# A change to a kernel

A Trainium2 kernel in Tile for eight cores. Each change is traced through the code before it is run; then its result is given, and at the end why.

## The inputs

From the reference program:

~~~python
kernel_name = 'mk_adaln_ffn_d1_seqx_r4_5651e8'
_drawn_inputs = setup_float32
def setup_float32(seed: int=0):
    np.random.seed(seed)
    _w = jnp.asarray
    def _rec_inputs():
        import jax
        import jax.numpy as jnp
        _rk = jax.random.key(0)
        x = 7.22e-05 + 1 * jax.random.normal(jax.random.fold_in(_rk, 1), (8, 512, 256), jnp.float32)
        _lenS = 512 - jax.random.randint(jax.random.fold_in(_rk, 7), (8,), 0, max(1, 512 // 4) + 1, jnp.int32)
        _lenS2 = 512 - jax.random.randint(jax.random.fold_in(_rk, 8), (8,), 0, max(1, 512 // 4) + 1, jnp.int32)
        cond_2048 = 0.997298 + 0.498944 * jax.random.normal(jax.random.fold_in(_rk, 11), (8, 512), jnp.float32)
        return (x, cond_2048)
    x, cond_2048 = _rec_inputs()
    def _L0_cond_setup():
        import jax, jax.numpy as jnp
        import numpy as np
        EPS_IN = 1e-05
        EPS_DM = 1e-08
        def _dcoef(weight, style):
            return jax.lax.rsqrt(jnp.einsum('oi,bi->bo', jnp.square(weight), jnp.square(style)) + EPS_DM)
        key = jax.random.key(0)
        ks = jax.random.split(key, 7)
        B, S, H = (8, 256, 256)
        lim = 1.0 / np.sqrt(H)
        u = lambda k, shp: jax.random.uniform(k, shp, jnp.float32, -lim, lim)
        return {'x': jax.random.normal(ks[0], (B, S, H), jnp.float32), 'q_weight': u(ks[1], (H, H)), 'k_weight': u(ks[2], (H, H)), 'v_weight': u(ks[3], (H, H)), 'w_weight': u(ks[4], (H, H)), 'u_weight': u(ks[5], (H, H)), 'styles': jax.random.normal(ks[6], (B, 2 * H), jnp.float32) * 0.5 + 1.0, 'num_heads': 16}
    _L0_cond_all = _L0_cond_setup()
    _L0_cond_in = {k: v for k, v in _L0_cond_all.items() if k in ('q_weight', 'k_weight', 'v_weight', 'w_weight', 'u_weight')}
    del _L0_cond_all
    def _L0_ffn_setup():
        import jax, jax.numpy as jnp
        import numpy as np
        INT8_MAX = 127.0
        def _absmax_scale(x, axes):
            amax = jnp.max(jnp.abs(x), axis=axes, keepdims=True)
            return jnp.maximum(amax, 1e-12) / INT8_MAX
        key = jax.random.key(0)
        k1, k2 = jax.random.split(key)
        lhs = jax.random.normal(k1, (4, 2048, 256), dtype=jnp.float32)
        rhs = jax.random.normal(k2, (256, 256), dtype=jnp.float32)
        return {'lhs': lhs, 'rhs': rhs}
    _L0_ffn_all = _L0_ffn_setup()
    _L0_ffn_in = {k: v for k, v in _L0_ffn_all.items() if k in ('rhs',)}
    del _L0_ffn_all
    return {'x': x, 'cond_2048': cond_2048, 'L0_cond_q_weight': _L0_cond_in['q_weight'], 'L0_cond_k_weight': _L0_cond_in['k_weight'], 'L0_cond_v_weight': _L0_cond_in['v_weight'], 'L0_cond_w_weight': _L0_cond_in['w_weight'], 'L0_cond_u_weight': _L0_cond_in['u_weight'], 'L0_ffn_rhs': _L0_ffn_in['rhs']}
def setup_float32(seed=0):
    import zlib
    import numpy as np
    out = dict(_drawn_inputs(seed))
    spreads = {}
    factors = {}
    for name, (base, spread) in spreads.items():
        noise = np.random.default_rng([zlib.crc32(name.encode()), seed]).standard_normal(out[name].shape)
        drawn = base * np.exp(spread * noise) if base else spread * noise
        out[name] = jnp.asarray(drawn.astype(out[name].dtype))
    for name, factor in factors.items():
        out[name] = (out[name] * factor).astype(out[name].dtype)
    return out
def setup_inputs():
    return {k: jnp.asarray(v).astype(jnp.bfloat16) for k, v in setup_float32(0).items()}
~~~

## The kernel

This version passes the check below.

~~~python
from concourse import bass, mybir
from concourse.libnrt import (
    PhysicalAddress,
    get_dma_mask_from_physical,
    logical_to_physical_core_id,
)
BF = mybir.dt.bfloat16
F16 = mybir.dt.float16
F32 = mybir.dt.float32
I32 = mybir.dt.int32
ACT = mybir.ActivationFunctionType
ALU = mybir.AluOpType
AX = mybir.AxisListType
ENG = mybir.EngineType
GROUP = [list(range(8))]
SAFE = 64.0
def input_shard_spec():
    ranks = ("core_a", "core_b", "hbm")
    return {"x": (ranks, None, None), "cond_2048": (ranks, None)}
def _core0_of(arm):
    first = arm.logical - arm.logical % 8
    return logical_to_physical_core_id(first, arm.node_id_4, trn_type="TRN2")
def kernel(tc, ins, outs):
    nc = tc.nc
    V, S, T, G = nc.vector, nc.scalar, nc.tensor, nc.gpsimd
    x_in, cond = ins["x"], ins["cond_2048"]
    out = outs[0]
    with (
        tc.sbuf_pool(name="sb", bufs=1) as sb,
        tc.tile_pool(name="work", bufs=2) as wk,
        tc.tile_pool(name="ps", bufs=2, space=bass.MemoryType.PSUM) as ps,
    ):
        every = sb.tile([128, 8, 4, 256], BF, name="every")
        o_all = sb.tile([128, 4, 256], BF, name="o_all")
        with tc.collective(replica_groups=GROUP, shared_outs=[every[:]], sems=4) as cc:
            with tc.manual_schedule():
                _compute(tc, ins, sb, wk, ps, o_all)
            _deliver(tc, cc, every, o_all, out)
def _deliver(tc, cc, every, o_all, out):
    nc = tc.nc
    out_v = out.rearrange("r (p j) n -> p r j n", j=4)
    for arm in tc.SwitchCoreId([ENG.Pool, ENG.SP], n=256):
        rank = arm.logical % 8
        dst = _core0_of(arm)
        for j in range(4):
            recv = cc.sems[j]
            if rank == 0:
                if j == 0:
                    cc.wait_entry_barrier(synchronizes=[every[:]])
                nc.sync.dma_start(out=out_v[:, 0, j, :], in_=o_all[:, j, :])
                inc = 0
                for r in range(1, 8):
                    src = logical_to_physical_core_id(arm.logical + r, arm.node_id_4, trn_type="TRN2")
                    inc += bin(get_dma_mask_from_physical(src, dst)).count("1")
                cc.wait_inc(recv, inc, acquire=[every[:, :, j, :]])
                nc.sync.dma_start(out=out_v[:, 1:8, j, :], in_=every[:, 1:8, j, :])
            else:
                pa = PhysicalAddress.from_phys(dst, node_id=arm.node_id_4)
                cc.remote_dma(
                    every[:, rank, j, :], o_all[:, j, :], remote_sem=recv, pid=pa.pnc,
                    routing_id=pa.rid, dma_engine_mask=get_dma_mask_from_physical(int(arm) % 128, dst),
                )
def _compute(tc, ins, sb, wk, ps, o_all):
    nc = tc.nc
    V, S, T, G = nc.vector, nc.scalar, nc.tensor, nc.gpsimd
    x_in, cond = ins["x"], ins["cond_2048"]
    def bank(shape, dt, name, tag="m"):
        return ps.tile(shape, dt, name=name, tag=tag, bufs={"s": 3, "pvsm": 1, "m": 1}[tag])
    x = sb.tile([128, 4, 256], BF, name="x")
    sB = sb.tile([128, 512], BF, name="sB")
    x_v = x_in[0].rearrange("(p j) h -> p j h", j=4)
    w = {n: sb.tile([128, 2, 256], BF, name="w_" + n) for n in "qkvwu"}
    rhs = sb.tile([128, 2, 256], BF, name="rhs")
    def load_w(eng, n):
        eng.dma_start(out=w[n][:], in_=ins["L0_cond_%s_weight" % n].rearrange("(c p) h -> p c h", p=128))
    nc.sync.dma_start(out=x[:, 0:2, :], in_=x_v[:, 0:2, :])
    nc.scalar.dma_start(out=sB[:], in_=cond[0, :].partition_broadcast(128))
    load_w(nc.scalar, "q")
    load_w(nc.sync, "k")
    nc.sync.dma_start(out=x[:, 2:4, :], in_=x_v[:, 2:4, :])
    for n in "vwu":
        load_w(nc.sync, n)
    nc.sync.dma_start(out=rhs[:], in_=ins["L0_ffn_rhs"].rearrange("(c p) n -> p c n", p=128))
    S.preload_act_table_set("natural_log_exp_and_others")
    zero = sb.tile([128, 512], BF, name="zero")
    V.memset(zero[:], 0.0)
    ident = sb.tile([128, 128], BF, name="ident")
    G.affine_select(
        out=ident[:], in_=zero[:, 0:128], compare_op=ALU.not_equal, fill=1.0, base=0,
        pattern=[[-1, 128]], channel_multiplier=1,
    )
    ones = sb.tile([128, 2, 32], BF, name="ones")
    V.memset(ones[:], 0.0)
    V.memset(ones[:, 0, 0:16], 1.0)
    V.memset(ones[:, 1, 16:32], 1.0)
    e5 = sb.tile([128, 1], F32, name="e5")
    V.memset(e5[:], 1e-5)
    e8 = sb.tile([128, 1], F32, name="e8")
    V.memset(e8[:], 1e-8)
    wqk = sb.tile([128, 2, 2, 512], BF, name="wqk")
    wqk2 = sb.tile([128, 2, 2, 512], BF, name="wqk2")
    vaug = sb.tile([128, 4, 512], BF, name="vaug")
    V.memset(wqk[:], 0.0)
    G.memset(wqk2[:], 0.0)
    kone = sb.tile([128, 1], F32, name="kone")
    V.memset(kone[:], 0.0)
    blk = sb.tile([128, 32], BF, name="blk")
    V.memset(blk[:], 1.0)
    G.memset(vaug[:], 0.0)
    identh = sb.tile([128, 128], F16, name="identh")
    onerow = sb.tile([128, 128], F32, name="onerow")
    def late_constants():
        for j in range(4):
            G.affine_select(
                out=kone[:], in_=kone[:], compare_op=ALU.not_equal, fill=1.0,
                base=-(32 * j + 16), pattern=[[0, 1]], channel_multiplier=1,
            )
        G.affine_select(out=blk[:], in_=blk[:], compare_op=ALU.is_ge, fill=0.0, base=0, pattern=[[-32, 32]], channel_multiplier=1)
        G.affine_select(out=blk[:], in_=blk[:], compare_op=ALU.is_ge, fill=0.0, base=15, pattern=[[32, 32]], channel_multiplier=-1)
        G.tensor_copy(identh[:], ident[:])
        G.memset(onerow[:], 1.0)
    late_constants()
    def spin(n, cols=512):
        wp = bank([128, 512], F32, "wp", "pvsm")
        for _ in range(n):
            T.matmul(wp[:, 0:cols], zero[:, 0:128], zero[:, 0:cols])
    spin(7)
    scol_p = bank([128, 4], F32, "scol_p")
    for i in range(4):
        T.matmul(scol_p[:, i : i + 1], sB[0:1, i * 128 : (i + 1) * 128], ones[0:1, 0, 0:1])
    scol = sb.tile([128, 4], F32, name="scol")
    scol2 = sb.tile([128, 2], BF, name="scol2")
    S.copy(scol[:], scol_p[:])
    S.activation(scol2[:], scol_p[:, 0:2], ACT.Square)
    xs = sb.tile([128, 4, 256], BF, name="xs")
    st = sb.tile([128, 4, 6], F32, name="st")
    mv = sb.tile([128, 4, 2], F32, name="mv")
    rstd = sb.tile([128, 4], F32, name="rstd")
    xn = sb.tile([128, 4, 256], BF, name="xn")
    xT = sb.tile([128, 2, 512], BF, name="xT")
    def stats(j):
        V.tensor_tensor(xs[:, j, :], x[:, j, :], sB[:, 0:256], ALU.mult)
        V.bn_stats(st[:, j, :], xs[:, j, :])
    def aggregate(h):
        for j in (2 * h, 2 * h + 1):
            V.bn_aggr(mv[:, j, :], st[:, j, :])
    def root(h):
        s = slice(2 * h, 2 * h + 2)
        S.activation(rstd[:, s], mv[:, s, 1], ACT.Ln, bias=e5[:])
        S.activation(rstd[:, s], rstd[:, s], ACT.Exp, scale=-0.5)
    def scale_x(j):
        V.tensor_scalar(xn[:, j, :], xs[:, j, :], mv[:, j, 0:1], rstd[:, j : j + 1], ALU.subtract, ALU.mult)
    stats(0)
    stats(1)
    aggregate(0)
    def spread(ap, e):
        return ap.rearrange("p c (o j e d) -> p (c o) j e d", o=2, j=4, e=2)[:, :, :, e, :]
    def slots(ap, e):
        return ap.rearrange("p c (o e j s) -> p (c o) e j s", o=2, e=2, j=4)[:, :, e, :, 0:16]
    def flip_w(src, name, tag="m"):
        p_ = bank([128, 2, 256], BF, name, tag)
        for oc in range(2):
            for c in range(2):
                T.transpose(p_[:, c, oc * 128 : (oc + 1) * 128], src[:, oc, c * 128 : (c + 1) * 128], ident[:])
        return p_
    wt = {}
    for i, nm in ((1, "k"), (0, "q")):
        wt[i] = flip_w(w[nm], "wqk_p", "s")
    dqk = sb.tile([128, 4, 2], F32, name="dqk")
    def demod_qk(gs):
        d_p = bank([128, 4, 2], F32, "d_p")
        for g in gs:
            for i in range(2):
                for c in range(2):
                    T.matmul(
                        d_p[:, g, i : i + 1], wqk2[:, i, c, g * 128 : (g + 1) * 128],
                        scol2[:, c : c + 1], start=(c == 0), stop=(c == 1),
                    )
        gs = slice(gs[0], gs[-1] + 1)
        return d_p[:, gs, :], dqk[:, gs, :]
    def copy_q(e):
        S.copy(slots(wqk[:, 0], e), spread(wt[0][:], e))
    def square_q(e):
        S.activation(slots(wqk2[:, 0], e), spread(wt[0][:], e), ACT.Square)
    def square_k(e):
        V.tensor_tensor(slots(wqk2[:, 1], e), slots(wqk[:, 1], e), slots(wqk[:, 1], e), ALU.mult)
    for e in range(2):
        V.tensor_copy(slots(wqk[:, 1], e), spread(wt[1][:], e))
    root(0)
    scale_x(0)
    scale_x(1)
    copy_q(0)
    square_q(0)
    copy_q(1)
    square_k(0)
    square_k(1)
    spin(4, 256)
    xt_p = bank([128, 2, 1024], BF, "xt_p", "s")
    for i in range(2):
        for c in range(2):
            T.transpose(xt_p[:, c, i * 128 : (i + 1) * 128], xn[:, i, c * 128 : (c + 1) * 128], ident[:])
    d0, dq0 = demod_qk([0])
    S.activation(dq0, d0, ACT.Ln, bias=e8[:])
    V.tensor_copy(xT[:, 0, 0:256], xt_p[:, 0, 0:256])
    S.copy(xT[:, 1, 0:256], xt_p[:, 1, 0:256])
    S.activation(dq0, dq0, ACT.Exp, scale=-0.5)
    square_q(1)
    spin(4, 256)
    stats(2)
    qkT = sb.tile([128, 2, 4, 512], BF, name="qkT")
    qT, kT = qkT[:, 0], qkT[:, 1]
    def project(g, h, tag="m"):
        ts = slice(h * 256, h * 256 + 256)
        p_ = bank([128, 2, 256], F32, "qk_p", tag)
        for i in range(2):
            for c in range(2):
                T.matmul(p_[:, i, :], wqk[:, i, c, g * 128 : (g + 1) * 128], xT[:, c, ts], start=(c == 0), stop=(c == 1))
        V.tensor_tensor(qkT[:, :, g, ts], p_[:], dqk[:, g, :].unsqueeze(2).to_broadcast([128, 2, 256]), ALU.mult)
    def project_first():
        ts = slice(0, 256)
        for i in (1, 0):
            p_ = bank([128, 256], F32, "qk_p", "s")
            for c in range(2):
                T.matmul(p_[:], wqk[:, i, c, 0:128], xT[:, c, ts], start=(c == 0), stop=(c == 1))
            if i:
                V.tensor_scalar(kT[:, 0, ts], p_[:], dqk[:, 0, 1:2], None, ALU.mult)
            else:
                S.activation(qT[:, 0, ts], p_[:], ACT.Copy, scale=dqk[:, 0, 0:1])
    wvT = sb.tile([128, 2, 256], BF, name="wvT")
    def project_v(h, tag="m"):
        v_p = bank([128, 2, 256], F32, "v_p", tag)
        for k2 in range(2):
            for c in range(2):
                kt = h * 2 + k2
                T.matmul(v_p[:, k2, :], xT[:, c, kt * 128 : (kt + 1) * 128], wvT[:, c, :], start=(c == 0), stop=(c == 1))
        for e in range(2):
            src = v_p[:].rearrange("p c (o j e d) -> p (c o) j e d", o=2, j=4, e=2)[:, :, :, e, :]
            dst = vaug[:, h * 2 : h * 2 + 2, :].rearrange("p c (o e j s) -> p (c o) e j s", o=2, e=2, j=4)
            V.tensor_copy(dst[:, :, e, :, e * 16 : e * 16 + 16], src)
    def score(s_ap, u, j, kt):
        oc, q0, nq, e = u[:4]
        r = slice(32 * j, 32 * j + 32)
        T.matmul(s_ap, kT[r, oc * 2 + e, kt * 128 : (kt + 1) * 128], qT[r, oc * 2 + e, q0 : q0 + nq])
    def qk(us):
        nq, kts = us[0][2], us[0][4]
        tiles = [bank([128, 2, len(kts), nq], F32, "s_p", "s") for _ in us]
        fill(us, tiles)
        return tiles
    def fill(us, tiles):
        for k, kt in enumerate(us[0][4]):
            for u, s_p in zip(us, tiles):
                for j2 in range(2):
                    score(s_p[:, j2, k, :], u, u[5] * 2 + j2, kt)
    def expo(s_p, u):
        pt = wk.tile([128, 2, len(u[4]), u[2]], BF, name="pt", bufs=10)
        S.activation(pt[:], s_p[:], ACT.Exp, scale=0.25)
        return pt
    acc = {}
    def weigh(u, pts, pvsm=None):
        oc, q0, nq, e, kts, _ = u
        if pvsm is None:
            if (oc, q0) not in acc:
                acc[oc, q0] = bank([128, 2, nq], F32, "pvsm", "pvsm")
            pvsm = acc[oc, q0]
        for k, kt in enumerate(kts):
            first, last = e == 0 and kt == 0, e == 1 and kt == 3
            for part in range(2):
                for j in range(4):
                    r = slice(32 * j, 32 * j + 32)
                    c0 = (oc * 2 + e) * 128 + 32 * j
                    lhs = ones[:, e, :] if part else vaug[:, kt, c0 : c0 + 32]
                    T.matmul(
                        pvsm[r, part, :], lhs, pts[j // 2][:, j % 2, k, :], start=first and part == 0, stop=last,
                        tile_position=(0, 32 * j), skip_group_check=True,
                    )
    def keep(u, n):
        pvsm = acc[u[0], u[1]]
        for _ in range(n):
            for j in range(4):
                T.matmul(
                    pvsm[32 * j : 32 * j + 32, 1, :], ones[:, 0, :], zero[:, 0 : u[2]], start=False, stop=False,
                    tile_position=(0, 32 * j), skip_group_check=True,
                )
    ats = {}
    rec = {}
    def unload(oc, q0):
        pvsm = acc.pop((oc, q0))
        nq = pvsm.shape[2]
        rec[oc, q0] = sb.tile([128, 2, nq], F32, name="r%d_%d" % (oc, q0))
        V.tensor_copy(rec[oc, q0][:], pvsm[:])
    def invert(oc, q0, lo):
        r_ = rec[oc, q0][:, 1, lo : lo + 128]
        V.reciprocal(r_, r_)
    def normalise(oc, q0):
        r_ = rec[oc, q0]
        at = sb.tile([128, r_.shape[2]], BF, name="at%d_%d" % (oc, q0))
        V.scalar_tensor_tensor(at[:], r_[:, 0, :], cvec[:, oc : oc + 1], r_[:, 1, :], ALU.mult, ALU.mult)
        ats[oc, q0] = at
    def normalise_last(oc, q0):
        pvsm = acc.pop((oc, q0))
        r_ = sb.tile([128, 128], F32, name="rl")
        at = sb.tile([128, 128], BF, name="at%d_%d" % (oc, q0))
        S.activation(r_[:], pvsm[:, 1, :], ACT.Ln)
        S.activation(r_[:], r_[:], ACT.Exp, scale=-1.0)
        V.scalar_tensor_tensor(at[:], pvsm[:, 0, :], cvec[:, oc : oc + 1], r_[:], ALU.mult, ALU.mult)
        ats[oc, q0] = at
    d2 = sb.tile([128, 6], F32, name="d2")
    cvec = sb.tile([128, 2], F32, name="cvec")
    wvT2 = sb.tile([128, 2, 256], BF, name="wvT2")
    wsc = {n: sb.tile([128, 2, 256], BF, name="wsc" + n) for n in "wu"}
    wwT = sb.tile([128, 2, 256], BF, name="wwT")
    wuT = sb.tile([128, 2, 256], BF, name="wuT")
    M = sb.tile([128, 2, 256], BF, name="M")
    ws = {}
    def square_v():
        V.tensor_tensor(wvT2[:], wvT[:], wvT[:], ALU.mult)
    def style_w(n):
        ws[n] = sb.tile([128, 2, 256], F32, name="ws" + n)
        for oc in range(2):
            G.tensor_tensor(ws[n][:, oc, :], w[n][:, oc, :], sB[:, 256:512], ALU.mult)
    def sum_w(n, i):
        for oc in range(2):
            junk = wk.tile([128, 256], BF, name="junk")
            V.scalar_tensor_tensor(
                junk[:], ws[n][:, oc, :], 1.0, ws[n][:, oc, :], ALU.mult, ALU.mult,
                accum_out=d2[:, i + oc : i + oc + 1],
            )
    def demod_v():
        dv_p = bank([128, 2], F32, "dv_p")
        for oc in range(2):
            for c in range(2):
                T.matmul(dv_p[:, oc : oc + 1], wvT2[:, c, oc * 128 : (oc + 1) * 128], scol2[:, c : c + 1], start=(c == 0), stop=(c == 1))
        V.tensor_copy(d2[:, 0:2], dv_p[:])
    def demod():
        S.activation(d2[:], d2[:], ACT.Ln, bias=e8[:])
        S.activation(d2[:], d2[:], ACT.Exp, scale=-0.5)
    def scale_w():
        V.tensor_tensor(cvec[:], d2[:, 0:2], scol[:, 2:4], ALU.mult)
        for i, n in ((2, "w"), (4, "u")):
            for oc in range(2):
                V.tensor_scalar(wsc[n][:, oc, :], w[n][:, oc, :], d2[:, i + oc : i + oc + 1], None, ALU.mult)
    def flip_u():
        p_ = flip_w(wsc["u"], "wut_p")
        for c in range(2):
            V.tensor_scalar(wuT[:, c, :], p_[:, c, :], cvec[:, c : c + 1], None, ALU.mult)
    def flip_ww():
        p_ = flip_w(wsc["w"], "wwt_p")
        V.tensor_copy(wwT[:], p_[:])
    def merge():
        m_p = bank([128, 2, 256], F32, "m_p")
        for hc in range(2):
            for c in range(2):
                T.matmul(m_p[:, hc, :], w["v"][:, c, hc * 128 : (hc + 1) * 128], wuT[:, c, :], start=(c == 0), stop=(c == 1))
        V.tensor_copy(M[:], m_p[:])
    ramax = sb.tile([128, 2], F32, name="ramax")
    rsc = sb.tile([128, 2], F32, name="rsc")
    rinv = sb.tile([128, 2], F32, name="rinv")
    rq = sb.tile([128, 2, 256], F16, name="rq")
    rqT = sb.tile([128, 2, 256], BF, name="rqT")
    dg = sb.tile([128, 2, 128], F32, name="dg")
    rrow = sb.tile([128, 256], F32, name="rrow")
    def rhs_a():
        p_ = bank([128, 2, 256], BF, "rt_p")
        for kc in range(2):
            for c in range(2):
                T.transpose(p_[:, c, kc * 128 : (kc + 1) * 128], rhs[:, kc, c * 128 : (c + 1) * 128], ident[:])
        V.tensor_reduce(ramax[:], p_[:], AX.X, ALU.max, apply_absolute_value=True)
        V.tensor_scalar(rsc[:], ramax[:], 1e-12, 1.0 / 127.0, ALU.max, ALU.mult)
        V.reciprocal(rinv[:], rsc[:])
        for c in range(2):
            V.tensor_scalar(rq[:, c, :], p_[:, c, :], rinv[:, c : c + 1], 1536.0, ALU.mult, ALU.add)
        for c in range(2):
            G.tensor_scalar(dg[:, c, :], ident[:], rsc[:, c : c + 1], None, ALU.mult)
    def rhs_b():
        p_ = bank([128, 2, 256], F16, "r2_p")
        for c in range(2):
            for kc in range(2):
                T.transpose(p_[:, kc, c * 128 : (c + 1) * 128], rq[:, c, kc * 128 : (kc + 1) * 128], identh[:])
        V.tensor_scalar(rqT[:], p_[:], 1536.0, None, ALU.subtract)
    def rhs_c():
        rr_p = bank([128, 256], F32, "rr_p")
        for c in range(2):
            T.matmul(rr_p[:, c * 128 : (c + 1) * 128], onerow[:], dg[:, c, :])
        V.tensor_copy(rrow[:], rr_p[:])
    qsq = sb.tile([128, 4, 512], BF, name="qsq")
    ksq = sb.tile([128, 4, 512], BF, name="ksq")
    nmx = sb.tile([128, 2], F32, name="nmx")
    npr = sb.tile([128, 1], F32, name="npr")
    bad = sb.tile([128, 1], BF, name="bad")
    cnt = sb.tile([1, 1], I32, name="cnt")
    def square(g0, h, eng=G):
        ts, gs = slice(h * 256, h * 256 + 256), slice(g0, g0 + 2)
        for src, dst in ((qT, qsq), (kT, ksq)):
            eng.tensor_tensor(dst[:, gs, ts], src[:, gs, ts], src[:, gs, ts], ALU.mult)
    def norms(i):
        p_ = bank([128, 512], F32, "nrm")
        for g in range(4):
            T.matmul(p_[32 * g : 32 * g + 32, :], blk[:], (qsq, ksq)[i][:, g, :], tile_position=(0, 32 * g), skip_group_check=True)
        V.tensor_reduce(nmx[:, i : i + 1], p_[:], AX.X, ALU.max)
    def norms_test():
        V.tensor_tensor(npr[:], nmx[:, 0:1], nmx[:, 1:2], ALU.mult)
        V.tensor_scalar(bad[:], npr[:], (4.0 * SAFE) ** 2, None, ALU.is_gt)
    def norms_count():
        p_ = bank([1, 1], F32, "nc_p")
        T.matmul(p_[:], bad[:], ones[:, 0, 0:1])
        V.tensor_copy(cnt[:], p_[:])
    def shifted(redo, pre):
        V.tensor_scalar(kT, kT, kone[:], None, ALU.add)
        for g in range(4):
            for qt in range(4):
                mx = wk.tile([128, 4, 32], F32, name="mx")
                V.memset(mx[:], 0.0)
                for j in range(4):
                    r = slice(32 * j, 32 * j + 32)
                    p_ = bank([128, 512], F32, "mx_p")
                    T.matmul(p_[:], qT[r, g, qt * 128 : (qt + 1) * 128], kT[r, g, :])
                    V.tensor_reduce(mx[:, j, 16:17], p_[:], AX.X, ALU.max)
                mxb = wk.tile([128, 128], BF, name="mxb")
                V.tensor_scalar(mxb[:], mx[:].rearrange("p j s -> p (j s)"), -1.0, None, ALU.mult)
                t_p = bank([128, 128], BF, "mt_p")
                T.transpose(t_p[:], mxb[:], ident[:])
                qs = qT[:, g, qt * 128 : (qt + 1) * 128]
                V.tensor_tensor(qs, qs, t_p[:], ALU.add)
        held = acc[redo[-1]]
        for oc, q0 in redo:
            for e in range(2):
                for kts in ((0, 1), (2, 3)):
                    pts = []
                    u = (oc, q0, 256, e, kts, 0)
                    for jj in range(2):
                        pt = wk.tile([128, 2, 2, 256], BF, name="pt", bufs=10)
                        for j2 in range(2):
                            s_p = bank([128, 2, 256], F32, "s1_p")
                            for k, kt in enumerate(kts):
                                score(s_p[:, k, :], u, jj * 2 + j2, kt)
                            S.activation(pt[:, j2], s_p[:], ACT.Exp, scale=0.25)
                        pts.append(pt)
                    weigh(u, pts, held)
            if (oc, q0) in rec:
                V.tensor_copy(rec[oc, q0][:], held[:])
                for lo in (0, 128):
                    invert(oc, q0, lo)
        fill(*pre)
    tl = {}
    c1536 = sb.tile([128, 1], F32, name="c1536")
    G.memset(c1536[:], 1536.0)
    def tail_y(j, late=False):
        y_p = bank([128, 256], F32, "y_p", "s" if late else "m")
        for c in range(2):
            T.matmul(y_p[:], xT[:, c, j * 128 : (j + 1) * 128], M[:, c, :], start=(c == 0), stop=False)
        return y_p
    def tail_a(j, late=False, y_p=None):
        if y_p is None:
            y_p = tail_y(j)
        q0, lo = (0, j * 128) if j < 2 else (j * 128, 0)
        for oc in range(2):
            T.matmul(y_p[:], ats[oc, q0][:, lo : lo + 128], wwT[:, oc, :], start=False, stop=(oc == 1))
        am = wk.tile([128, 1], F32, name="am")
        V.tensor_reduce(am[:], y_p[:], AX.X, ALU.max, apply_absolute_value=True)
        ls = wk.tile([128, 1], F32, name="ls")
        V.tensor_scalar(ls[:], am[:], 1e-12, 1.0 / 127.0, ALU.max, ALU.mult)
        li = wk.tile([128, 1], F32, name="li")
        V.reciprocal(li[:], ls[:])
        yq = wk.tile([128, 256], F16, name="yq")
        if late:
            S.activation(yq[:], y_p[:], ACT.Identity, scale=li[:], bias=c1536[:])
        else:
            V.tensor_scalar(yq[:], y_p[:], li[:], 1536.0, ALU.mult, ALU.add)
        tl[j] = ls, yq
    def tail_b(j, late=False):
        ls, yq = tl[j]
        t_p = bank([128, 2, 128], F16, "t_p")
        for c in range(2):
            T.transpose(t_p[:, c, :], yq[:, c * 128 : (c + 1) * 128], identh[:])
        yT = wk.tile([128, 2, 128], BF, name="yT")
        V.tensor_scalar(yT[:], t_p[:], 1536.0, None, ALU.subtract)
        tl[j] = ls, yT
    def tail_c(j, late=False):
        ls, yT = tl[j]
        f_p = bank([128, 256], F32, "f_p", "s" if late else "m")
        for c in range(2):
            T.matmul(f_p[:], yT[:, c, :], rqT[:, c, :], start=(c == 0), stop=(c == 1))
        f_s = wk.tile([128, 256], F32, name="f_s")
        V.scalar_tensor_tensor(f_s[:], f_p[:], ls[:], rrow[:], ALU.mult, ALU.mult)
        V.tensor_tensor(o_all[:, j, :], f_s[:], x[:, j, :], ALU.add)
    groups = []
    for oc in range(2):
        for kts in ((0, 1), (2, 3)):
            groups += [[(oc, 0, 256, e, kts, jj) for jj in range(2)] for e in range(2)]
    for q0 in (256, 384):
        for oc in range(2):
            groups += [[(oc, q0, 128, e, (0, 1, 2, 3), jj) for jj in range(2)] for e in range(2)]
    n = len(groups)
    def flip_x23():
        p_ = bank([128, 2, 256], BF, "xt_p")
        for i in range(2):
            for c in range(2):
                T.transpose(p_[:, c, i * 128 : (i + 1) * 128], xn[:, 2 + i, c * 128 : (c + 1) * 128], ident[:])
        V.tensor_copy(xT[:, :, 256:512], p_[:])
    def flip_v():
        p_ = flip_w(w["v"], "wvt_p", "s")
        wv_p.append(p_)
    wv_p = []
    project_first()
    dr, dqr = demod_qk([1, 2, 3])
    S.activation(dqr, dr, ACT.Ln, bias=e8[:])
    S.activation(dqr, dqr, ACT.Exp, scale=-0.5)
    stats(3)
    aggregate(1)
    root(1)
    flip_v()
    tiles = {0: qk(groups[0])}
    project(1, 0)
    V.tensor_copy(wvT[:], wv_p[0][:])
    scale_x(2)
    scale_x(3)
    spin(4, 256)
    flip_x23()
    spin(2, 256)
    def L(f, *a):
        return lambda: f(*a)
    ahead = {
        0: [L(project, 0, 1)],
        1: [L(project, 1, 1)],
        2: [L(project, 3, 0)],
        3: [L(project_v, 1)],
        4: [demod_v],
        5: [L(norms, 0)],
        6: [rhs_b],
        7: [rhs_c],
        8: [flip_u],
        9: [merge],
        10: [L(tail_a, 0)],
        11: [L(tail_b, 0)],
        12: [L(tail_a, 1)],
        13: [L(tail_b, 1)],
        14: [L(tail_a, 2)],
        15: [L(tail_b, 2)],
    }
    behind = {
        0: [L(spin, 2, 256), L(project_v, 0, "pvsm"), L(square, 0, 0), square_v],
        1: [L(project, 2, 0, "pvsm")],
        2: [L(project, 2, 1, "pvsm"), L(square, 2, 0), L(square, 0, 1)],
        3: [L(project, 3, 1), L(style_w, "w"), L(style_w, "u"), L(square, 2, 1, V)],
        4: [rhs_a],
        5: [L(norms, 1), norms_test],
        6: [norms_count, L(sum_w, "w", 2), L(sum_w, "u", 4), L(invert, 0, 0, 0)],
        7: [demod, scale_w, L(invert, 0, 0, 128)],
        8: [flip_ww, L(invert, 1, 0, 0), L(normalise, 0, 0)],
        9: [L(invert, 1, 0, 128), L(normalise, 1, 0)],
        10: [L(invert, 0, 256, 0), L(normalise, 0, 256)],
        11: [L(tail_c, 0)],
        12: [L(invert, 1, 256, 0), L(normalise, 1, 256)],
        13: [L(tail_c, 1)],
        14: [L(invert, 0, 384, 0), L(normalise, 0, 384)],
        15: [L(tail_c, 2)],
    }
    sums = {0: [], 1: [], 2: [], 3: [0], 4: [1, 2], 5: [3], 6: [4, 5], 7: [6], 8: []}
    free = {5: (0, 0), 8: (1, 0), 10: (0, 256), 12: (1, 256), 14: (0, 384)}
    pts = {}
    for p in range(n):
        if p == 8:
            weigh(groups[7][0], pts.pop(7))
            flag = nc.values_load(cnt[0:1, 0:1], engines=(ENG.PE, ENG.Activation, ENG.DVE), min_val=0, max_val=128)
            with tc.If(flag > 0, preferred_fallthrough_block=False):
                shifted([(0, 0), (1, 0)], (groups[8], tiles[8]))
        ta, tb = tiles.pop(p)
        pa = expo(ta, groups[p][0])
        if p + 1 < n:
            tiles[p + 1] = qk(groups[p + 1])
        pts[p] = pa, expo(tb, groups[p][1])
        if p == 8:
            unload(*free[8])
        for f in ahead.get(p, []):
            f()
        for g in sums.get(p, [p - 1]):
            if g in pts:
                weigh(groups[g][0], pts.pop(g))
                keep(groups[g][0], 2 * 256 // groups[g][0][2])
        if p in free and p != 8:
            unload(*free[p])
        for f in behind.get(p, []):
            f()
    y3 = tail_y(3, True)
    weigh(groups[n - 1][0], pts.pop(n - 1))
    normalise_last(1, 384)
    tail_a(3, True, y3)
    tail_b(3, True)
    tail_c(3, True)
~~~

## The check

Each version is built for the chip and then run in the instruction-level simulator with its race detector on. The run must end, and the outputs must be finite and agree with the reference within bounds. A version can fail by a data race, a semaphore race, a deadlock, NaN or inf, wrong values, a read of memory that it has not written, or a refusal by the build. The simulator fills memory that was never written with NaN and refuses most reads of bytes that still belong to an earlier tile. Tile gives a tile its slot at its first write; tiles of one tag take their slots in the order in which the code first writes them, while other ready work may be reordered; a deadlock over slots is found when the kernel is built.

## Change 1, to the kernel above

~~~diff
--- before.py
+++ after.py
@@ -99,14 +99,14 @@
     V.memset(e8[:], 1e-8)
     wqk = sb.tile([128, 2, 2, 512], BF, name="wqk")
     wqk2 = sb.tile([128, 2, 2, 512], BF, name="wqk2")
-    vaug = sb.tile([128, 4, 512], BF, name="vaug")
+    vaug = sb.tile([128, 4, 16, 32], BF, name="vaug")
     V.memset(wqk[:], 0.0)
     G.memset(wqk2[:], 0.0)
     kone = sb.tile([128, 1], F32, name="kone")
     V.memset(kone[:], 0.0)
     blk = sb.tile([128, 32], BF, name="blk")
     V.memset(blk[:], 1.0)
-    G.memset(vaug[:], 0.0)
+    G.memset(vaug[:], 1.0)
     identh = sb.tile([128, 128], F16, name="identh")
     onerow = sb.tile([128, 128], F32, name="onerow")
     def late_constants():
@@ -233,10 +233,7 @@
             for c in range(2):
                 kt = h * 2 + k2
                 T.matmul(v_p[:, k2, :], xT[:, c, kt * 128 : (kt + 1) * 128], wvT[:, c, :], start=(c == 0), stop=(c == 1))
-        for e in range(2):
-            src = v_p[:].rearrange("p c (o j e d) -> p (c o) j e d", o=2, j=4, e=2)[:, :, :, e, :]
-            dst = vaug[:, h * 2 : h * 2 + 2, :].rearrange("p c (o e j s) -> p (c o) e j s", o=2, e=2, j=4)
-            V.tensor_copy(dst[:, :, e, :, e * 16 : e * 16 + 16], src)
+        V.tensor_copy(vaug[:, h * 2 : h * 2 + 2, :, 0:16], v_p[:].rearrange("p c (n d) -> p c n d", n=16))
     def score(s_ap, u, j, kt):
         oc, q0, nq, e = u[:4]
         r = slice(32 * j, 32 * j + 32)
@@ -252,58 +249,43 @@
                 for j2 in range(2):
                     score(s_p[:, j2, k, :], u, u[5] * 2 + j2, kt)
     def expo(s_p, u):
-        pt = wk.tile([128, 2, len(u[4]), u[2]], BF, name="pt", bufs=10)
+        pt = wk.tile([128, 2, len(u[4]), u[2]], BF, name="pt", bufs=12)
         S.activation(pt[:], s_p[:], ACT.Exp, scale=0.25)
         return pt
     acc = {}
-    def weigh(u, pts, pvsm=None):
-        oc, q0, nq, e, kts, _ = u
-        if pvsm is None:
+    def weigh(u, pt, held=None):
+        oc, q0, nq, e, kts, jj = u
+        if held is None:
             if (oc, q0) not in acc:
-                acc[oc, q0] = bank([128, 2, nq], F32, "pvsm", "pvsm")
-            pvsm = acc[oc, q0]
-        for k, kt in enumerate(kts):
-            first, last = e == 0 and kt == 0, e == 1 and kt == 3
-            for part in range(2):
-                for j in range(4):
-                    r = slice(32 * j, 32 * j + 32)
-                    c0 = (oc * 2 + e) * 128 + 32 * j
-                    lhs = ones[:, e, :] if part else vaug[:, kt, c0 : c0 + 32]
+                acc[oc, q0] = bank([128, nq // 128, 8, 32], F32, "pvsm", "pvsm")
+            held = acc[oc, q0]
+        for j2 in range(2):
+            hd = 2 * (jj * 2 + j2) + e
+            for k, kt in enumerate(kts):
+                for t in range(nq // 128):
                     T.matmul(
-                        pvsm[r, part, :], lhs, pts[j // 2][:, j % 2, k, :], start=first and part == 0, stop=last,
-                        tile_position=(0, 32 * j), skip_group_check=True,
+                        held[:, t, hd, :], pt[:, j2, k, t * 128 : (t + 1) * 128], vaug[:, kt, oc * 8 + hd, :],
+                        start=(jj == 0 and j2 == 0 and e == 0 and kt == 0 and t == 0),
+                        stop=(kt == 3), skip_group_check=True,
                     )
-    def keep(u, n):
-        pvsm = acc[u[0], u[1]]
-        for _ in range(n):
-            for j in range(4):
-                T.matmul(
-                    pvsm[32 * j : 32 * j + 32, 1, :], ones[:, 0, :], zero[:, 0 : u[2]], start=False, stop=False,
-                    tile_position=(0, 32 * j), skip_group_check=True,
-                )
-    ats = {}
-    rec = {}
-    def unload(oc, q0):
-        pvsm = acc.pop((oc, q0))
-        nq = pvsm.shape[2]
-        rec[oc, q0] = sb.tile([128, 2, nq], F32, name="r%d_%d" % (oc, q0))
-        V.tensor_copy(rec[oc, q0][:], pvsm[:])
-    def invert(oc, q0, lo):
-        r_ = rec[oc, q0][:, 1, lo : lo + 128]
-        V.reciprocal(r_, r_)
-    def normalise(oc, q0):
-        r_ = rec[oc, q0]
-        at = sb.tile([128, r_.shape[2]], BF, name="at%d_%d" % (oc, q0))
-        V.scalar_tensor_tensor(at[:], r_[:, 0, :], cvec[:, oc : oc + 1], r_[:, 1, :], ALU.mult, ALU.mult)
-        ats[oc, q0] = at
-    def normalise_last(oc, q0):
-        pvsm = acc.pop((oc, q0))
-        r_ = sb.tile([128, 128], F32, name="rl")
-        at = sb.tile([128, 128], BF, name="at%d_%d" % (oc, q0))
-        S.activation(r_[:], pvsm[:, 1, :], ACT.Ln)
-        S.activation(r_[:], r_[:], ACT.Exp, scale=-1.0)
-        V.scalar_tensor_tensor(at[:], pvsm[:, 0, :], cvec[:, oc : oc + 1], r_[:], ALU.mult, ALU.mult)
-        ats[oc, q0] = at
+    at = sb.tile([128, 4, 256], BF, name="at")
+    atT = sb.tile([128, 2, 512], BF, name="atT")
+    def finish(oc, q0, held=None):
+        if held is None:
+            held = acc.pop((oc, q0))
+        nt = held.shape[1]
+        rec = wk.tile([128, nt, 8], F32, name="rec")
+        V.reciprocal(rec[:], held[:, :, :, 16])
+        V.tensor_tensor(
+            at[:, q0 // 128 : q0 // 128 + nt, oc * 128 : (oc + 1) * 128].rearrange("p t (n d) -> p t n d", n=8),
+            held[:, :, :, 0:16], rec[:].unsqueeze(3).to_broadcast([128, nt, 8, 16]), ALU.mult,
+        )
+    def flip_at(ts, ocs=(0, 1)):
+        p_ = bank([128, len(ocs), len(ts) * 128], BF, "at_p")
+        for i, oc in enumerate(ocs):
+            for k, t in enumerate(ts):
+                T.transpose(p_[:, i, k * 128 : (k + 1) * 128], at[:, t, oc * 128 : (oc + 1) * 128], ident[:])
+        V.tensor_copy(atT[:, ocs[0] : ocs[-1] + 1, ts[0] * 128 : ts[-1] * 128 + 128], p_[:])
     d2 = sb.tile([128, 6], F32, name="d2")
     cvec = sb.tile([128, 2], F32, name="cvec")
     wvT2 = sb.tile([128, 2, 256], BF, name="wvT2")
@@ -345,7 +327,8 @@
             V.tensor_scalar(wuT[:, c, :], p_[:, c, :], cvec[:, c : c + 1], None, ALU.mult)
     def flip_ww():
         p_ = flip_w(wsc["w"], "wwt_p")
-        V.tensor_copy(wwT[:], p_[:])
+        for c in range(2):
+            V.tensor_scalar(wwT[:, c, :], p_[:, c, :], cvec[:, c : c + 1], None, ALU.mult)
     def merge():
         m_p = bank([128, 2, 256], F32, "m_p")
         for hc in range(2):
@@ -404,7 +387,7 @@
         p_ = bank([1, 1], F32, "nc_p")
         T.matmul(p_[:], bad[:], ones[:, 0, 0:1])
         V.tensor_copy(cnt[:], p_[:])
-    def shifted(redo, pre):
+    def shifted(redo, pend, pre):
         V.tensor_scalar(kT, kT, kone[:], None, ALU.add)
         for g in range(4):
             for qt in range(4):
@@ -421,25 +404,24 @@
                 T.transpose(t_p[:], mxb[:], ident[:])
                 qs = qT[:, g, qt * 128 : (qt + 1) * 128]
                 V.tensor_tensor(qs, qs, t_p[:], ALU.add)
-        held = acc[redo[-1]]
-        for oc, q0 in redo:
-            for e in range(2):
-                for kts in ((0, 1), (2, 3)):
-                    pts = []
-                    u = (oc, q0, 256, e, kts, 0)
-                    for jj in range(2):
-                        pt = wk.tile([128, 2, 2, 256], BF, name="pt", bufs=10)
-                        for j2 in range(2):
-                            s_p = bank([128, 2, 256], F32, "s1_p")
-                            for k, kt in enumerate(kts):
-                                score(s_p[:, k, :], u, jj * 2 + j2, kt)
-                            S.activation(pt[:, j2], s_p[:], ACT.Exp, scale=0.25)
-                        pts.append(pt)
-                    weigh(u, pts, held)
-            if (oc, q0) in rec:
-                V.tensor_copy(rec[oc, q0][:], held[:])
-                for lo in (0, 128):
-                    invert(oc, q0, lo)
+        def again(us, pts=None):
+            out = []
+            for i, u in enumerate(us):
+                pt = pts[i] if pts else wk.tile([128, 2, 2, 256], BF, name="pt", bufs=12)
+                for j2 in range(2):
+                    s_p = bank([128, 2, 256], F32, "s1_p")
+                    for k, kt in enumerate(u[4]):
+                        score(s_p[:, k, :], u, u[5] * 2 + j2, kt)
+                    S.activation(pt[:, j2], s_p[:], ACT.Exp, scale=0.25)
+                out.append(pt)
+            return out
+        held = acc[1, 0]
+        for i, us in enumerate(redo):
+            for u, pt in zip(us, again(us)):
+                weigh(u, pt, held)
+            if i == 3:
+                finish(0, 0, held)
+        again(*pend)
         fill(*pre)
     tl = {}
     c1536 = sb.tile([128, 1], F32, name="c1536")
@@ -449,12 +431,13 @@
         for c in range(2):
             T.matmul(y_p[:], xT[:, c, j * 128 : (j + 1) * 128], M[:, c, :], start=(c == 0), stop=False)
         return y_p
-    def tail_a(j, late=False, y_p=None):
+    def tail_a(j, late=False, y_p=None, ocs=(0, 1)):
         if y_p is None:
             y_p = tail_y(j)
-        q0, lo = (0, j * 128) if j < 2 else (j * 128, 0)
-        for oc in range(2):
-            T.matmul(y_p[:], ats[oc, q0][:, lo : lo + 128], wwT[:, oc, :], start=False, stop=(oc == 1))
+        for oc in ocs:
+            T.matmul(y_p[:], atT[:, oc, j * 128 : (j + 1) * 128], wwT[:, oc, :], start=False, stop=(oc == 1))
+        if ocs[-1] == 0:
+            return
         am = wk.tile([128, 1], F32, name="am")
         V.tensor_reduce(am[:], y_p[:], AX.X, ALU.max, apply_absolute_value=True)
         ls = wk.tile([128, 1], F32, name="ls")
@@ -522,68 +505,66 @@
     ahead = {
         0: [L(project, 0, 1)],
         1: [L(project, 1, 1)],
-        2: [L(project, 3, 0)],
-        3: [L(project_v, 1)],
-        4: [demod_v],
+        2: [L(project_v, 1)],
+        3: [L(project, 2, 1)],
+        4: [L(project, 3, 1)],
         5: [L(norms, 0)],
-        6: [rhs_b],
-        7: [rhs_c],
+        6: [norms_count],
+        7: [demod_v],
         8: [flip_u],
         9: [merge],
-        10: [L(tail_a, 0)],
-        11: [L(tail_b, 0)],
-        12: [L(tail_a, 1)],
-        13: [L(tail_b, 1)],
+        10: [rhs_c],
+        11: [L(tail_a, 0)],
+        12: [L(tail_b, 0)],
+        13: [L(tail_c, 0), L(flip_at, [2])],
         14: [L(tail_a, 2)],
         15: [L(tail_b, 2)],
     }
     behind = {
-        0: [L(spin, 2, 256), L(project_v, 0, "pvsm"), L(square, 0, 0), square_v],
+        0: [L(project_v, 0, "pvsm"), L(square, 0, 0), square_v, L(style_w, "w"), L(style_w, "u")],
         1: [L(project, 2, 0, "pvsm")],
-        2: [L(project, 2, 1, "pvsm"), L(square, 2, 0), L(square, 0, 1)],
-        3: [L(project, 3, 1), L(style_w, "w"), L(style_w, "u"), L(square, 2, 1, V)],
-        4: [rhs_a],
+        2: [L(project, 3, 0, "pvsm"), L(square, 0, 1)],
+        3: [L(square, 2, 0)],
+        4: [L(square, 2, 1, V)],
         5: [L(norms, 1), norms_test],
-        6: [norms_count, L(sum_w, "w", 2), L(sum_w, "u", 4), L(invert, 0, 0, 0)],
-        7: [demod, scale_w, L(invert, 0, 0, 128)],
-        8: [flip_ww, L(invert, 1, 0, 0), L(normalise, 0, 0)],
-        9: [L(invert, 1, 0, 128), L(normalise, 1, 0)],
-        10: [L(invert, 0, 256, 0), L(normalise, 0, 256)],
-        11: [L(tail_c, 0)],
-        12: [L(invert, 1, 256, 0), L(normalise, 1, 256)],
-        13: [L(tail_c, 1)],
-        14: [L(invert, 0, 384, 0), L(normalise, 0, 384)],
+        6: [rhs_a, L(sum_w, "w", 2)],
+        7: [rhs_b, L(sum_w, "u", 4), demod],
+        8: [scale_w, flip_ww],
+        9: [L(flip_at, [0, 1])],
+        12: [L(tail_a, 1)],
+        13: [L(tail_b, 1)],
+        14: [L(tail_c, 1)],
         15: [L(tail_c, 2)],
     }
-    sums = {0: [], 1: [], 2: [], 3: [0], 4: [1, 2], 5: [3], 6: [4, 5], 7: [6], 8: []}
-    free = {5: (0, 0), 8: (1, 0), 10: (0, 256), 12: (1, 256), 14: (0, 384)}
+    sums = {0: [], 1: [], 2: [], 3: [0, 1], 4: [2, 3]}
+    done = {3: (0, 0), 7: (1, 0), 9: (0, 256), 11: (1, 256), 13: (0, 384), 15: (1, 384)}
     pts = {}
     for p in range(n):
         if p == 8:
-            weigh(groups[7][0], pts.pop(7))
             flag = nc.values_load(cnt[0:1, 0:1], engines=(ENG.PE, ENG.Activation, ENG.DVE), min_val=0, max_val=128)
             with tc.If(flag > 0, preferred_fallthrough_block=False):
-                shifted([(0, 0), (1, 0)], (groups[8], tiles[8]))
+                shifted(groups[0:7], (groups[7], pts[7]), (groups[8], tiles[8]))
         ta, tb = tiles.pop(p)
         pa = expo(ta, groups[p][0])
         if p + 1 < n:
             tiles[p + 1] = qk(groups[p + 1])
         pts[p] = pa, expo(tb, groups[p][1])
-        if p == 8:
-            unload(*free[8])
         for f in ahead.get(p, []):
             f()
         for g in sums.get(p, [p - 1]):
-            if g in pts:
-                weigh(groups[g][0], pts.pop(g))
-                keep(groups[g][0], 2 * 256 // groups[g][0][2])
-        if p in free and p != 8:
-            unload(*free[p])
+            for u, pt in zip(groups[g], pts.pop(g)):
+                weigh(u, pt)
+            if g in done:
+                finish(*done[g])
         for f in behind.get(p, []):
             f()
     y3 = tail_y(3, True)
-    weigh(groups[n - 1][0], pts.pop(n - 1))
-    normalise_last(1, 384)
-    tail_a(3, True, y3)
+    flip_at([3], (0,))
+    tail_a(3, True, y3, (0,))
+    for u, pt in zip(groups[n - 1], pts.pop(n - 1)):
+        weigh(u, pt)
+    finish(*done[n - 1])
+    flip_at([3], (1,))
+    tail_a(3, True, y3, (1,))
     tail_b(3, True)
     tail_c(3, True)
~~~

### Trace

1. Hunks in order.
- `vaug` becomes [128, 4, 16, 32], filled with 1.0 instead of 0.0; its byte size is unchanged.
- `project_v` makes one copy into `vaug[..., 0:16]`.
- `pt` goes from 10 to 12 bufs. `weigh` now makes `pt` stationary and writes `held[:, t, hd, :]`, in a [128, nq//128, 8, 32] F32 tile of tag "pvsm".
- `keep`, `unload`, `invert`, `normalise`, `normalise_last`, `rec` and `ats` go; `finish`, `flip_at`, `at` and `atT` arrive.
- `flip_ww` now scales by `cvec`.
- `shifted` redoes groups 0 to 6 and recomputes the pending group 7.
- `tail_a` reads `atT` and takes `ocs`.
- The tables `ahead`, `behind`, `sums` and `done` are rearranged, as is the ending.

2. Does the head index agree? `score` uses row block j = jj*2+j2 and slot oc*2+e. `spread` orders a projection row as (o j e d), so the head is o*8 + 2j + e. `hd = 2 * (jj * 2 + j2) + e`, with `vaug[:, kt, oc * 8 + hd, :]`, gives the same. For oc=1, jj=1, j2=0, e=1, hd=5 and the head is 13. Columns 0:16 hold v and columns 16:32 stay 1.0, so `held[..., 16]` is the sum of the exponentials. The index closes.

3. Shapes of the matmul: `pt[:, j2, k, t*128:...]` is 128 keys by 128 queries and the moving operand is 128 keys by 32, so the output is 128 by 32 fp32. For nq=256 the tile is 2*8*32*4 = 2048 B, exactly one bank; for 128 it is 1024 B in a bank. Legal.

4. Does the single `start` lose partial sums? It is true only at jj=0, j2=0, e=0, kt=0, t=0. For (0,0) the first group is 0 and its first unit has jj=0, so this is the first matmul issued in the bank. The Trainium skill's PSUM page says that `first_mm` clears the bits over the whole bank in the quadrants written, and that a later write without it overwrites where the bit is clear and adds where it is set. The other heads and t=1 use disjoint columns: first write overwrites, later kt adds. Correct for (0,0), and the same for (1,0) beginning at group 4 and (0,256) at group 8.

5. Order of tag "pvsm" with one slot: `project_v(0)` in behind 0, `project(2,0)` in behind 1, `project(3,0)` in behind 2, each drained by its own copy. The first `weigh` is at p=3 (groups 0 and 1), p=4 takes 2 and 3, and `finish(0, 0)` releases. Group 4 at p=5 opens (1,0), finished at p=8 after group 7. Group 8 at p=9 opens (0,256). No overlap.

6. Score inputs: p=1 issues `qk(groups[2])`, g=0 with keys 256 on, and `project(0,1)` is in ahead 0. p=3 issues group 4, which needs g=2, first half: behind 1. p=4 issues group 5, g=3: behind 2. p=5 issues group 6, needing `project(2,1)`: ahead 3. p=6 issues group 7, needing `project(3,1)`: ahead 4. All written first. `project_v(1)` in ahead 2 precedes group 2's `weigh` at p=4.

7. Norms: `square(0,0)` behind 0, `square(0,1)` behind 2, `square(2,0)` behind 3, `square(2,1)` behind 4, then `norms(0)` ahead 5, `norms(1)` and `norms_test` behind 5, and `norms_count` ahead 6, before the load of `cnt` at p=8. Holds.

8. `pt` in the `If`: at p=8 only the two tiles of `pts[7]` are live; 14 more are written in the branch and consumed pair by pair by `weigh`. Twelve slots taken from a free pool leave ten. Group 7 is rewritten in place by `again(*pend)` and then weighed after the branch into the bank that holds groups 4 to 6. Consistent.

9. Now the chain for the demodulated weights. `sum_w("w")` is behind 6; `demod_v` is ahead 7; `sum_w("u")` and then `demod` are behind 7, so `d2` is complete there. `scale_w` is now in `8: [scale_w, flip_ww]` of `behind`; before it was behind 7. Its consumer stays at `8: [L(flip_u)]` in `ahead`. Which comes first in trip p=8? The loop body runs `for f in ahead.get(p, [])`, then the sums, then `for f in behind.get(p, [])`. So `flip_u` is emitted before `scale_w`.

10. Is there any other writer of what `flip_u` reads? `flip_w(wsc["u"], "wut_p")` transposes `src[:, oc, c*128:...]`, that is `wsc["u"]`. That tile is created by `wsc = {n: sb.tile(...)}` and written only in `scale_w` by `V.tensor_scalar(wsc[n][:, oc, :], ...)`. No memset covers it. `flip_u` also reads `cvec[:, c : c + 1]`, written only by `V.tensor_tensor(cvec[:], ...)` in `scale_w`. Both operands are thus read with no earlier write in program order. A dependency tracker sees a read and then a write, so it would order the write after the read. `scale_w` cannot be pulled ahead, and no wait repairs it.

11. Consequence if the read went through: NaN from `wsc["u"]` would enter `wuT`, `merge` at ahead 9 would put it in `M`, and every `tail_y` would carry it to the outputs. The read itself comes earlier, at the PE transpose in trip 8.

12. Remaining places. `flip_ww` comes after `scale_w` in behind 8, and `cvec[:, c]` matches the channel rows of `p_[:, c, :]`. `flip_at([0, 1])` in behind 9 follows `finish(1, 0)` at p=8. `flip_at([2])` in ahead 13 follows `finish(1, 256)` at p=12, and `tail_a(2)` is ahead 14. `rhs_a` behind 6, `rhs_b` behind 7 and `rhs_c` ahead 10 precede `tail_c(0)` at ahead 13. In the ending `flip_at([3], (0,))` follows `finish(0, 384)` at p=14. `finish` gives VectorE one PSUM input and one SBUF input, which the Trainium skill's PSUM page allows. None of these adds a fault.

13. Weighing: one fault, certain on every schedule, because the only writer of `wsc["u"]` and `cvec` is emitted after their first reader. The expected outcome is a read of never-written memory by `flip_u`'s transposes. How the builder treats a tile read before its first write is not printed, so a refusal, a stall at build time, or NaN reported downstream are lesser possibilities.

Verdict before the run: it reads memory that it has not written, or goes out of bounds (chance of passing: 3 in 100).

### Result

The version read memory that it had not written, or went out of bounds.

~~~text
concourse.bass_interp.WorkerFailure: Worker process crashed during simulation: 1 (exit code 1), 2 (exit code 1), 3 (exit code 1), 4 (exit code 1), 5 (exit code 1), 6 (exit code 1), 7 (exit code 1), 8 (exit code 1)
Worker 1 raised RuntimeError: Attempt to read data for sbuf tensor cvec_253 (id: 42) accessed memory that's uninitialized
(The other workers' errors are in this exception's `raised`, and on stderr.)
~~~

## Trying a fix

Steps 9 and 10 found it. `cvec_253` is the tile `cvec`, whose first reader `flip_u` in ahead 8 precedes its only writer `scale_w` in behind 8; `wsc["u"]` shares the slip. The repair puts `scale_w` after `demod` in behind 7, covering both.

~~~diff
--- before.py
+++ after.py
@@ -529,6 +529,6 @@
         5: [L(norms, 1), norms_test],
         6: [rhs_a, L(sum_w, "w", 2)],
-        7: [rhs_b, L(sum_w, "u", 4), demod],
-        8: [scale_w, flip_ww],
+        7: [rhs_b, L(sum_w, "u", 4), demod, scale_w],
+        8: [flip_ww],
         9: [L(flip_at, [0, 1])],
         12: [L(tail_a, 1)],
~~~

`d2` is complete after `demod` in behind 7, so `scale_w` there fills `cvec` and both `wsc` tiles before `flip_u` and `flip_ww`. It takes no PSUM bank and no new tile. The remaining risk is a second fault hidden by the early stop, such as the single start per bank, the new transposes of `at`, or the accuracy of the reordered rounding. The recount of heads, slots and tail order finds none, so a pass is likely. Chance of passing: 88 in 100.

The patched version passed the check.

The run confirms the order cure: `cvec` and `wsc["u"]` now have their writer before `flip_u`. It does not print whether the `If` was taken, and was not on a chip. The patch gives up only the later place of `scale_w`, returning it to `behind` 7; the front of `ahead` 8, before `flip_u`, is another place that the code allows.

## Why change 1 failed

Tile orders accesses by the order in which the code writes them, so a write that the code places after a read waits for that read rather than feeding it. Trip `p == 8` runs its whole `ahead` list before its `behind` list. In the passing kernel `scale_w` stood in `behind` 7, a trip before `flip_u`, and that protected the read.

A chip would be harmed: `wuT`, then `M`, would be built from whatever those SBUF bytes held (not run). This rests on the code and the message.

The trace in hindsight. Steps 9 and 10 decided it and hold. Step 9 misquotes the entry of `ahead`, which the code writes as `8: [flip_u]`, without `L`; the order it draws is right all the same.

Step 11's "The read itself comes earlier, at the PE transpose in trip 8" fits the order of the code, but that is not the read that was reported. Step 13 is false in expecting "a read of never-written memory by `flip_u`'s transposes": the reported read is of `cvec`, which only the `V.tensor_scalar` of `flip_u` makes before `scale_w`. The message does not say why the transposes of `wsc["u"]` were not reported.

The result settles the doubt in step 13 about a refusal or stall at build time: the program was built and ran into the simulator. The patched version also closes the places listed in steps 2 to 7 and 12 as far as the simulator goes; of step 8 it shows that the branch builds, but not that it was run.

To carry over. When a change moves an entry between lists that a loop runs one after the other, or to another trip of the same list, check that each write on which a read depends is still emitted before that read, since Tile takes dependences from that order.
